# A change to a kernel

A Trainium2 kernel in raw Bass. Each change is traced through the code before it is run; then its result is given, and at the end why.

## The inputs

From the reference program:

~~~python
kernel_name = 'mk_dlrm_tower_d1_rec_r8_524a89'
~~~

The reference program's inputs, by name, type and shape:

~~~text
dense_ctx: float32 [512, 16]
ids: int32 [512, 39]
tbl_0: float32 [1250, 16]
tbl_1: float32 [1250, 16]
tbl_2: float32 [125000, 16]
tbl_3: float32 [1250, 16]
tbl_4: float32 [1250, 16]
tbl_5: float32 [125000, 16]
tbl_6: float32 [125000, 16]
tbl_7: float32 [12500, 16]
tbl_8: float32 [125000, 16]
tbl_9: float32 [1000, 16]
tbl_10: float32 [1000, 16]
tbl_11: float32 [125000, 16]
tbl_12: float32 [1000, 16]
tbl_13: float32 [1250, 16]
tbl_14: float32 [1000, 16]
tbl_15: float32 [12500, 16]
tbl_16: float32 [1250, 16]
tbl_17: float32 [125000, 16]
tbl_18: float32 [1000, 16]
tbl_19: float32 [12500, 16]
tbl_20: float32 [12500, 16]
tbl_21: float32 [12500, 16]
tbl_22: float32 [1000, 16]
tbl_23: float32 [12500, 16]
tbl_24: float32 [12500, 16]
tbl_25: float32 [1000, 16]
tbl_26: float32 [12500, 16]
tbl_27: float32 [1000, 16]
tbl_28: float32 [125000, 16]
tbl_29: float32 [1000, 16]
tbl_30: float32 [1000, 16]
tbl_31: float32 [1250, 16]
tbl_32: float32 [1000, 16]
tbl_33: float32 [1250, 16]
tbl_34: float32 [12500, 16]
tbl_35: float32 [1250, 16]
tbl_36: float32 [1250, 16]
tbl_37: float32 [1000, 16]
tbl_38: float32 [12500, 16]
W_top1: float32 [400, 512]
b_top1: float32 [512]
W_top2: float32 [512, 256]
b_top2: float32 [256]
W_top3: float32 [256, 1]
L0_rec_w0: float32 [1521, 128]
L0_rec_w1: float32 [4992, 128]
L0_rec_w2: float32 [4992, 128]
L0_rec_b0: float32 [128]
L0_rec_b1: float32 [128]
L0_rec_b2: float32 [128]
~~~

## The kernel

This version passes the check below.

~~~python
import concourse.bass as bass
import numpy as np
from concourse import mybir
from contextlib import ExitStack
FIELDS = 39
EMB = 16
BATCH = 512
UNITS = 128
TOP1, TOP2 = 512, 256
CB = 32
CHUNKS = BATCH // CB
ROWS = CB * EMB
COLS = 128
TILES = ROWS // COLS
GATHERS = 10
SLOT_FIELDS = 128 // CB
LAST_SLOTS = FIELDS * CB - (GATHERS - 1) * 128
OFFSETS = (FIELDS + 1) // 2
PER_TILE = 128 // FIELDS
PAIR_TILES = -(-OFFSETS // PER_TILE)
PAIR_ROWS = PER_TILE * FIELDS
LAST_PAIR_ROWS = (OFFSETS - PER_TILE * (PAIR_TILES - 1)) * FIELDS
PAIR_OFFSETS = list(range(1, OFFSETS)) + [0]
PAIR_GROUPS = [[0, 1], [2, 3], [4, 5], [6]]
NP = len(PAIR_GROUPS)
SCRATCH_FIELDS = FIELDS + 5 * SLOT_FIELDS
DMA_SCRATCH = 4096
PER_BANK = 4
A_BANKS = 4
BANKS = -(-FIELDS // PER_BANK)
D_BANKS = BANKS - A_BANKS
A_FIELDS = A_BANKS * PER_BANK
D_FIELDS = FIELDS - A_FIELDS
A_RING, D_RING = 2, 3
SUMS = 4
PATTERN = ["D", "A", "D", "D", "A", "D", "A", "D", "D", "A"]
JOBS = []
for _it in range(CHUNKS + 1):
    JOBS += [(1, _it, _q) for _q in range(TILES)] if _it < CHUNKS else []
    JOBS += [(2, _it - 1, _q) for _q in range(TILES)] if _it else []
NJ = len(JOBS)
JOB_AT = {j: n for n, j in enumerate(JOBS)}
def step_at(it, q):
    return JOB_AT[(1, it, q) if q < TILES else (2, it - 1, q - TILES)]
FINISHES = [(0, 0, None, None), (0, 1, (1, 1), (1, 16)), (1, 0, (step_at(1, 0), 3), (step_at(1, 1), 3))]
for _it in range(1, CHUNKS + 1):
    if _it >= 2:
        _q = 0 if _it < CHUNKS else TILES
        FINISHES.append((2, _it - 2, (step_at(_it, _q), 3), (step_at(_it, _q + 1), 3)))
    if _it < CHUNKS - 1:
        FINISHES.append((0, _it + 1, (step_at(_it, 3), 3), (step_at(_it, 4), 3)))
    if _it < CHUNKS:
        FINISHES.append((1, _it, (step_at(_it, 4), 3), (step_at(_it, 5), 3)))
FINISHES.append((2, CHUNKS - 1, None, None))
FINISH_NO = {(k, c): f for f, (k, c, _, _) in enumerate(FINISHES)}
NORMS = [([(0, 0)], None, None, None), ([(0, 1)], (2, 0), (2, 0), (2, 4)),
         ([(1, 0)], (step_at(1, 1), 7), (step_at(1, 1), 3), (step_at(1, 2), 2))]
for _it in range(1, CHUNKS + 1):
    _items = [(0, _it + 1)] if _it < CHUNKS - 1 else []
    _items += [(1, _it)] if _it < CHUNKS else []
    _items += [(2, _it - 2)] if _it >= 2 else []
    NORMS.append((_items, (step_at(_it, 5), 7), (step_at(_it, 5), 3), (step_at(_it, 6), 2)))
NORMS.append(([(2, CHUNKS - 1)], None, None, None))
NORM_NO = {item: b for b, (items, _, _, _) in enumerate(NORMS) for item in items}
PAIRS_AT, PAIR_MATMULS_AT = {}, {}
for _c in range(1, CHUNKS):
    _it = _c - 1
    if _it == 0:
        _made = [(0, 3), (0, 8), (0, 13), (0, 18)]
        _summed = {(1, 0): [0, 1, 2, 3, 4, 5, 6]}
    else:
        _first = (step_at(_it, 0), 5) if _it == 1 else (step_at(_it - 1, 7), 12)
        _made = [_first, (step_at(_it, 0), 12), (step_at(_it, 1), 12), (step_at(_it, 2), 12)]
        _summed = {(step_at(_it, 1), 1): [0], (step_at(_it, 1), 4): [1], (step_at(_it, 1), 8): [2],
                   (step_at(_it, 2), 1): [3], (step_at(_it, 2), 4): [4], (step_at(_it, 2), 8): [5],
                   (step_at(_it, 3), 1): [6]}
    PAIRS_AT.update({at: (_c, p) for p, at in enumerate(_made)})
    PAIR_MATMULS_AT.update({at: (_c, tiles) for at, tiles in _summed.items()})
TURNS_AT = {((0, 8) if _c == 1 else (step_at(_c - 1, 3), 2)): _c for _c in range(1, CHUNKS)}
TURN_COPIES_AT = {((1, 0) if _c == 1 else (step_at(_c - 1, 3), 1)): _c for _c in range(1, CHUNKS)}
W2_PARTS = [(0, 7), (7, 14), (14, 21), (21, 27), (27, 33), (33, 39)]
W1_PARTS = [(0, 16), (16, 28), (28, 39)]
FEATURE_AT = [0, BATCH, 2 * BATCH + CB]
def cin_kernel(nc, idx_in, base_in, table, ctx_t, w0a, w0b, w1, w2, b0, b1, b2,
               w_top1, b_top1, w_top2, b_top2, w_top3, out):
    f32, f32r, i32 = mybir.dt.float32, mybir.dt.float32r, mybir.dt.int32
    ALU, ACT, AX = mybir.AluOpType, mybir.ActivationFunctionType, mybir.AxisListType
    F32_MAX = float(np.finfo(np.float32).max)
    scratch = nc.dram_tensor("x_scratch", [CHUNKS, SCRATCH_FIELDS * CB, EMB], f32, kind="Internal").ap()
    with ExitStack() as ctx:
        def sb(name, shape, dt=f32):
            return ctx.enter_context(nc.sbuf_tensor(name, shape, dt))
        def pb(name):
            return ctx.enter_context(nc.psum_tensor(name, [128, 512], f32))
        def sem(name):
            return ctx.enter_context(nc.semaphore(name))
        ids_sb = sb("ids_sb", [128, CHUNKS * GATHERS], i32)
        base_sb = sb("base_sb", [128, GATHERS], i32)
        idx = sb("idx", [128, 2, GATHERS], i32)
        gathered = sb("gathered", [128, 2, GATHERS, EMB])
        x_pairs = sb("x_pairs", [128, PAIR_TILES + 1, ROWS])
        x_rot = x_pairs[:, 0:PAIR_TILES, :]
        x_rep = x_pairs[:, PAIR_TILES, :]
        z0 = sb("z0", [128, PAIR_TILES, ROWS])
        w0_sb = sb("w0_sb", [128, PAIR_TILES, UNITS])
        w0b_sb = sb("w0b_sb", [128, PAIR_TILES, UNITS])
        ones = sb("ones", [128, 128])
        identity = sb("identity", [128, 128])
        w_raw = {k: sb(f"w{k}_raw", [128, FIELDS, UNITS]) for k in (1, 2)}
        w_hi = {k: sb(f"w{k}_hi", [128, FIELDS, UNITS], f32r) for k in (1, 2)}
        w_lo = {k: sb(f"w{k}_lo", [128, FIELDS, UNITS], f32r) for k in (1, 2)}
        t = sb("t", [128, 3, ROWS])
        squares = sb("squares", [128, ROWS])
        dsum = sb("dsum", [128, 3, CB])
        ssq = sb("ssq", [128, 3, CB])
        root = sb("root", [128, 3, CB])
        r = sb("r", [128, 3, CB])
        h = sb("h", [128, FEATURE_AT[2] + BATCH])
        prev = sb("prev", [128, 2, ROWS])
        prev_hi = {k: sb(f"prev{k}_hi", [128, 2, ROWS], f32r) for k in (1, 2)}
        prev_lo = {k: sb(f"prev{k}_lo", [128, 2, ROWS], f32r) for k in (1, 2)}
        x_col = sb("x_col", [128, 3, TILES, FIELDS + 1])
        sums = sb("sums", [128, SUMS, PER_BANK, UNITS])
        scaled = sb("scaled", [128, A_BANKS - 1, PER_BANK, UNITS])
        bias = sb("bias", [128, 3])
        top3_sb = sb("top3_sb", [128, TOP2 // 128])
        btop1_sb = sb("btop1_sb", [128, TOP1 // 128])
        btop2_sb = sb("btop2_sb", [128, TOP2 // 128])
        y_sb = sb("y_sb", [1, BATCH])
        top1_sb = w_raw[1][:, 0:12, :].rearrange("p (k a) u -> p k (a u)", k=3)
        top1c_sb = w_raw[1][0:EMB, 12:16, :].rearrange("p a u -> p (a u)")
        ctx_sb = w_raw[1][0:EMB, 16:20, :].rearrange("p a u -> p (a u)")
        top2_sb = w_raw[1][:, 20:28, :].rearrange("p (k a) u -> p k (a u)", k=TOP1 // 128)
        h1 = w_raw[2][:, 0:16, :].rearrange("p (k a) u -> p k (a u)", k=TOP1 // 128)
        h2 = w_raw[2][:, 16:24, :].rearrange("p (k a) u -> p k (a u)", k=TOP2 // 128)
        bank_a = [pb(f"bank_a{n}") for n in range(A_RING)]
        bank_d = [pb(f"bank_d{n}") for n in range(D_RING)]
        acc0 = pb("acc0")
        turned = pb("turned")
        small = pb("small")
        norm2 = small[:, 0:3 * CB]
        x_turned = small[:, 3 * CB:3 * CB + TILES * (FIELDS + 1)]
        ids_loaded = sem("ids_loaded")
        idx_made = sem("idx_made")
        gather_done = sem("gather_done")
        scratch_stored = sem("scratch_stored")
        pairs_loaded = [sem(f"pairs_loaded{p}") for p in range(NP)]
        w0_loaded = sem("w0_loaded")
        w0_folded = sem("w0_folded")
        bias_loaded = sem("bias_loaded")
        w_loaded = {k: sem(f"w{k}_loaded") for k in (1, 2)}
        w_hi_made = {k: sem(f"w{k}_hi_made") for k in (1, 2)}
        w_lo_made = {k: sem(f"w{k}_lo_made") for k in (1, 2)}
        ones_made = sem("ones_made")
        identity_made = sem("identity_made")
        pairs_made = sem("pairs_made")
        pairs_summed = sem("pairs_summed")
        x_turn_done = sem("x_turn_done")
        x_col_made = sem("x_col_made")
        a_ready = sem("a_ready")
        a_scaled = sem("a_scaled")
        a_added = sem("a_added")
        d_ready = sem("d_ready")
        d_added = sem("d_added")
        merged = sem("merged")
        turn_done = sem("turn_done")
        biased = sem("biased")
        squared = sem("squared")
        values_summed = sem("values_summed")
        squares_summed = sem("squares_summed")
        norm_done = sem("norm_done")
        root_done = sem("root_done")
        r_step = sem("r_step")
        h_ready = sem("h_ready")
        prev_made = {k: sem(f"prev{k}_made") for k in (1, 2)}
        prev_hi_made = {k: sem(f"prev{k}_hi_made") for k in (1, 2)}
        prev_lo_made = {k: sem(f"prev{k}_lo_made") for k in (1, 2)}
        top_loaded = sem("top_loaded")
        top_bias_loaded = sem("top_bias_loaded")
        h1_ps = sem("h1_ps")
        h1_done = sem("h1_done")
        h2_ps = sem("h2_ps")
        h2_done = sem("h2_done")
        y_ps = sem("y_ps")
        y_done = sem("y_done")
        y_stored = sem("y_stored")
        PAIR_LOADS = [sum(PER_TILE * g[0] + kk < OFFSETS for kk in range(PER_TILE)) + (PER_TILE if g[0] == 0 else 0)
                      for g in PAIR_GROUPS]
        R_STEPS = 4
        def d_fields_of(d):
            return min(PER_BANK, D_FIELDS - d * PER_BANK)
        def d_count(n, d):
            return n * D_FIELDS + min(PER_BANK * (d + 1), D_FIELDS)
        def x_of(c, q, m):
            return x_col[:, c % 3, q, m:m + 1]
        def bdim(ap):
            return ap.rearrange("p (b e) -> p b e", e=EMB)
        def feature_columns(items):
            k, c = items[0]
            first = h[:, FEATURE_AT[k] + c * CB:FEATURE_AT[k] + (c + 1) * CB]
            ats = [FEATURE_AT[k] + c * CB for k, c in items]
            steps = {b - a for a, b in zip(ats, ats[1:])} or {CB}
            assert len(steps) == 1
            return bass.AP(first.tensor, first.offset, [first.ap[0], [steps.pop(), len(items)], [1, CB]])
        block = ctx.enter_context(nc.Block())
        @block.gpsimd
        def _(pool):
            def make_rows(c):
                nc.gpsimd.tensor_tensor(out=idx[:, c % 2, :], in0=ids_sb[:, c * GATHERS:(c + 1) * GATHERS],
                                        in1=base_sb[:, :], op=ALU.add).then_inc(idx_made, 1)
            def start_chunk(c):
                if c >= 1:
                    pool.wait_ge(gather_done, c * 16 * GATHERS)
                if c >= 2:
                    pool.wait_ge(scratch_stored, (c - 1) * 48)
                pool.wait_ge(idx_made, c + 1)
                if c + 1 < CHUNKS:
                    make_rows(c + 1)
            def gather(c, j):
                n = 128 if j < GATHERS - 1 else LAST_SLOTS
                nc.gpsimd.indirect_dma_start(
                    out=gathered[0:n, c % 2, j, :], out_offset=None, in_=table[:, :],
                    in_offset=bass.IndirectOffsetOnAxis(ap=idx[0:n, c % 2, j:j + 1], axis=0)
                ).then_inc(gather_done, 16)
            def add_bank(n, a):
                pool.wait_ge(a_scaled, A_BANKS * n + a + 1)
                if a > 1:
                    pool.wait_ge(a_added, A_BANKS * n + a - 1)
                nc.gpsimd.tensor_tensor(out=sums[:, n % SUMS, :, :], in0=sums[:, n % SUMS, :, :],
                                        in1=scaled[:, a - 1, :, :], op=ALU.add).then_inc(a_added, 1)
            def halve(n):
                pool.wait_ge(a_added, A_BANKS * n + A_BANKS - 1)
                nc.gpsimd.tensor_tensor(out=sums[:, n % SUMS, 0:2, :], in0=sums[:, n % SUMS, 0:2, :],
                                        in1=sums[:, n % SUMS, 2:4, :], op=ALU.add).then_inc(a_added, 1)
            def low(k, c):
                pool.wait_ge(prev_hi_made[k], c + 1)
                nc.gpsimd.tensor_tensor(out=prev_lo[k][:, c % 2, :], in0=prev[:, k - 1, :],
                                        in1=prev_hi[k][:, c % 2, :].bitcast(f32),
                                        op=ALU.subtract).then_inc(prev_lo_made[k], 1)
            pool.wait_ge(ids_loaded, 32)
            make_rows(0)
            start_chunk(0)
            for j in range(GATHERS):
                gather(0, j)
            nc.gpsimd.memset(ones[:, :], 1.0).then_inc(ones_made, 1)
            pool.wait_ge(ones_made, 1)
            nc.gpsimd.affine_select(out=identity[:, :], in_=ones[:, :], pattern=[[-1, 128]], base=0,
                                    channel_multiplier=1, compare_op=ALU.is_equal,
                                    fill=0.0).then_inc(identity_made, 1)
            start_chunk(1)
            for j in range(GATHERS):
                gather(1, j)
            low(1, 0)
            for a in range(1, A_BANKS):
                add_bank(0, a)
            halve(0)
            for n in range(NJ):
                k, c, q = JOBS[n]
                it, place = (c, q) if k == 1 else (c + 1, q + TILES)
                lows = [(k + 1, c) for items, _, _, at in NORMS if at and at[0] == n for k, c in items if k < 2]
                per_step = 3 if it == 0 else 2
                first = place * per_step if it + 2 < CHUNKS else GATHERS
                if it + 2 < CHUNKS and place == 0:
                    start_chunk(it + 2)
                for a in range(1, A_BANKS):
                    if n + 1 < NJ:
                        add_bank(n + 1, a)
                    if a <= per_step and first + a - 1 < GATHERS:
                        gather(it + 2, first + a - 1)
                    if a == A_BANKS - 1 and lows:
                        low(*lows[0])
                if n + 1 < NJ:
                    halve(n + 1)
                for item in lows[1:]:
                    low(*item)
        @block.sync
        def _(sp):
            def store_chunk(c):
                g = gathered[:, c % 2, :, :]
                dst = scratch[c, :, :]
                full = (GATHERS - 1) * 128
                sp.wait_ge(gather_done, (c + 1) * 16 * GATHERS)
                sp.dma_start(dst[0:full, :].rearrange("(j p) e -> p j e", p=128),
                             g[:, 0:GATHERS - 1, :]).then_inc(scratch_stored, 16)
                sp.dma_start(dst[full:full + LAST_SLOTS, :].rearrange("(j p) e -> p j e", p=LAST_SLOTS),
                             g[0:LAST_SLOTS, GATHERS - 1:GATHERS, :]).then_inc(scratch_stored, 16)
                sp.dma_start(dst[FIELDS * CB:SCRATCH_FIELDS * CB, :].rearrange("(j p) e -> p j e", p=128),
                             g[:, 0:5, :]).then_inc(scratch_stored, 16)
            def load_pairs(c, p):
                rows = scratch[c, :, :].rearrange("(m b) e -> m (b e)", b=CB)
                tiles = PAIR_GROUPS[p]
                for kk in range(PER_TILE):
                    at = slice(kk * FIELDS, (kk + 1) * FIELDS)
                    if p == 0:
                        sp.dma_start(x_rep[at, :], rows[0:FIELDS, :]).then_inc(pairs_loaded[p], 16)
                    offsets = [PAIR_OFFSETS[PER_TILE * i + kk] for i in tiles if PER_TILE * i + kk < OFFSETS]
                    if offsets:
                        first = rows[offsets[0]:offsets[0] + FIELDS, :]
                        window = bass.AP(first.tensor, first.offset,
                                         [[ROWS, FIELDS], [PER_TILE * ROWS, len(offsets)], [1, ROWS]])
                        sp.dma_start(x_rot[at, tiles[0]:tiles[0] + len(offsets), :],
                                     window).then_inc(pairs_loaded[p], 16)
            sp.dma_start(ids_sb[:, :], idx_in).then_inc(ids_loaded, 16)
            sp.dma_start(base_sb[:, :], base_in).then_inc(ids_loaded, 16)
            store_chunk(0)
            for c in range(CHUNKS):
                sp.wait_ge(scratch_stored, (c + 1) * 48)
                if c:
                    sp.wait_ge(pairs_made, c * NP)
                    sp.wait_ge(x_turn_done, c)
                for p in range(NP):
                    load_pairs(c, p)
                if c + 1 < CHUNKS:
                    store_chunk(c + 1)
                if c == 2:
                    sp.wait_ge(w_lo_made[1], len(W1_PARTS))
                    sp.wait_ge(w_lo_made[2], len(W2_PARTS))
                    sp.dma_start(top1c_sb, w_top1[3 * 128:3 * 128 + EMB, :]).then_inc(top_loaded, 16)
                    sp.dma_start(ctx_sb, ctx_t).then_inc(top_loaded, 16)
                    sp.dma_start(top1_sb, w_top1[0:3 * 128, :].rearrange("(k p) n -> p k n", p=128)
                                 ).then_inc(top_loaded, 16)
                    sp.dma_start(top2_sb, w_top2.rearrange("(k p) n -> p k n", p=128)).then_inc(top_loaded, 16)
            sp.wait_ge(y_done, 1)
            sp.dma_start(out, y_sb[:, :]).then_inc(y_stored, 16)
            sp.wait_ge(y_stored, 16)
        @block.scalar
        def _(act):
            def split_high(k, part, lo, hi):
                act.wait_ge(w_loaded[k], 16 * (part + 1))
                nc.scalar.activation(w_hi[k][:, lo:hi, :], w_raw[k][:, lo:hi, :], ACT.Copy).then_inc(w_hi_made[k], 1)
            def scale_bank(n, a):
                k, c, q = JOBS[n]
                at = A_BANKS * n + a
                act.wait_ge(a_ready, at + 1)
                if a == 0:
                    if n >= SUMS:
                        act.wait_ge(turn_done, n - SUMS + 1)
                    to = sums[:, n % SUMS, :, :]
                else:
                    if n >= 1:
                        act.wait_ge(a_added, A_BANKS * (n - 1) + a)
                    to = scaled[:, a - 1, :, :]
                for i in range(PER_BANK):
                    op = nc.scalar.activation(to[:, i, :], bank_a[at % A_RING][:, i * UNITS:(i + 1) * UNITS], ACT.Copy,
                                              scale=x_of(c, q, a * PER_BANK + i))
                op.then_inc(a_scaled, 1)
            def copy_x(c):
                act.wait_ge(x_turn_done, c + 1)
                if c >= 3:
                    act.wait_ge(d_added, d_count(JOB_AT[2, c - 3, TILES - 1], D_BANKS - 1))
                nc.scalar.activation(x_col[:, c % 3, :, :], x_turned.rearrange("p (q m) -> p q m", m=FIELDS + 1),
                                     ACT.Copy).then_inc(x_col_made, 1)
            def finish(k, c):
                f = FINISH_NO[k, c]
                if k == 0:
                    act.wait_ge(pairs_summed, c + 1)
                else:
                    act.wait_ge(turn_done, JOB_AT[k, c, TILES - 1] + 1)
                ps = acc0 if k == 0 else turned
                if c:
                    if k < 2:
                        act.wait_ge(prev_made[k + 1], c)
                    else:
                        act.wait_ge(values_summed, FINISH_NO[k, c - 1] + 1)
                nc.scalar.activation(t[:, k, :], ps[:, :], ACT.Identity, bias=bias[:, k:k + 1]).then_inc(biased, 1)
                if f:
                    act.wait_ge(squares_summed, f)
                nc.scalar.activation(squares[:, :], ps[:, :], ACT.Square, bias=bias[:, k:k + 1]).then_inc(squared, 1)
            def roots(b):
                ks = [k for k, _ in NORMS[b][0]]
                act.wait_ge(norm_done, b + 1)
                if b:
                    act.wait_ge(r_step, b * R_STEPS)
                nc.scalar.activation(root[:, ks[0]:ks[-1] + 1, :],
                                     norm2[:, ks[0] * CB:(ks[-1] + 1) * CB].rearrange("p (k b) -> p k b", b=CB),
                                     ACT.Sqrt).then_inc(root_done, 1)
            def high(k, c):
                act.wait_ge(prev_made[k], c + 1)
                nc.scalar.activation(prev_hi[k][:, c % 2, :], prev[:, k - 1, :],
                                     ACT.Copy).then_inc(prev_hi_made[k], 1)
            act.dma_start(w0_sb[0:PAIR_ROWS, :, :], w0a).then_inc(w0_loaded, 16)
            act.dma_start(w0b_sb[0:PAIR_ROWS, :, :], w0b).then_inc(w0_loaded, 16)
            for k, b in enumerate((b0, b1, b2)):
                act.dma_start(bias[:, k:k + 1], b).then_inc(bias_loaded, 16)
            for part, (lo, hi) in enumerate(W1_PARTS):
                if part:
                    act.wait_ge(w_loaded[1], 16 * part)
                act.dma_start(w_raw[1][:, lo:hi, :], w1[:, lo:hi, :]).then_inc(w_loaded[1], 16)
            for part, (lo, hi) in enumerate(W1_PARTS):
                split_high(1, part, lo, hi)
            act.wait_ge(pairs_loaded[NP - 1], PAIR_LOADS[NP - 1] * 16)
            act.dma_start(top3_sb[:, :], w_top3).then_inc(top_bias_loaded, 16)
            act.dma_start(btop1_sb[:, :], b_top1).then_inc(top_bias_loaded, 16)
            act.dma_start(btop2_sb[:, :], b_top2).then_inc(top_bias_loaded, 16)
            act.dma_start(w_raw[2][:, 0:W2_PARTS[0][1], :], w2[:, 0:W2_PARTS[0][1], :]).then_inc(w_loaded[2], 16)
            act.wait_ge(bias_loaded, 48)
            copy_x(0)
            finish(0, 0)
            roots(0)
            high(1, 0)
            for a in range(A_BANKS):
                scale_bank(0, a)
            for n in range(NJ):
                highs = [(k + 1, c) for items, _, _, at in NORMS if at and at[0] == n for k, c in items if k < 2]
                if n < len(W2_PARTS):
                    lo, hi = W2_PARTS[n]
                    split_high(2, n, lo, hi)
                    if n + 1 < len(W2_PARTS):
                        lo, hi = W2_PARTS[n + 1]
                        act.dma_start(w_raw[2][:, lo:hi, :], w2[:, lo:hi, :]).then_inc(w_loaded[2], 16)
                for a in range(A_BANKS):
                    if n + 1 < NJ:
                        scale_bank(n + 1, a)
                    if (n, a) in TURN_COPIES_AT:
                        copy_x(TURN_COPIES_AT[n, a])
                    for b, (_, _, at, _) in enumerate(NORMS):
                        if at == (n, a):
                            roots(b)
                    for k, c, at, _ in FINISHES:
                        if at == (n, a):
                            finish(k, c)
                    if a >= 2 and a - 2 < len(highs):
                        high(*highs[a - 2])
            finish(2, CHUNKS - 1)
            roots(len(NORMS) - 1)
            act.wait_ge(top_bias_loaded, 3 * 16)
            tops = [acc0, bank_a[0], bank_a[1], bank_d[0]]
            for n in range(TOP1 // 128):
                act.wait_ge(h1_ps, n + 1)
                nc.scalar.activation(h1[:, n, :], tops[n][:, :], ACT.Relu,
                                     bias=btop1_sb[:, n:n + 1]).then_inc(h1_done, 1)
            for n in range(TOP2 // 128):
                act.wait_ge(h2_ps, n + 1)
                nc.scalar.activation(h2[:, n, :], bank_d[1 + n][:, :], ACT.Relu,
                                     bias=btop2_sb[:, n:n + 1]).then_inc(h2_done, 1)
            act.wait_ge(y_ps, 1)
            nc.scalar.copy(y_sb[:, :], turned[0:1, :]).then_inc(y_done, 1)
        @block.tensor
        def _(pe):
            def three_terms(bank, k, c, q, m, count):
                at = slice(q * COLS, (q + 1) * COLS)
                lo, hi = prev_lo[k][:, c % 2, at], prev_hi[k][:, c % 2, at]
                to = bank[:, 0:count * UNITS]
                w_h = w_hi[k][:, m:m + count, :].rearrange("p m u -> p (m u)")
                w_l = w_lo[k][:, m:m + count, :].rearrange("p m u -> p (m u)")
                nc.tensor.matmul(to, lo, w_h, start=True, stop=False)
                nc.tensor.matmul(to, hi, w_l, start=False, stop=False)
                return nc.tensor.matmul(to, hi, w_h, start=False, stop=True)
            def bank_for_act(n, a):
                k, c, q = JOBS[n]
                at = A_BANKS * n + a
                if n == 0:
                    m = a * PER_BANK
                    pe.wait_ge(w_lo_made[1], 1 + sum(m >= lo for lo, _ in W1_PARTS[1:]))
                if (k, c, q) == (2, 0, 0) and a == 0:
                    pe.wait_ge(w_lo_made[2], len(W2_PARTS))
                if q == 0 and a == 0:
                    pe.wait_ge(prev_lo_made[k], c + 1)
                if at >= A_RING:
                    pe.wait_ge(a_scaled, at - A_RING + 1)
                three_terms(bank_a[at % A_RING], k, c, q, a * PER_BANK, PER_BANK).then_inc(a_ready, 1)
            def bank_for_dve(n, d):
                k, c, q = JOBS[n]
                at = D_BANKS * n + d
                if n == 0:
                    pe.wait_ge(w_lo_made[1], len(W1_PARTS))
                if at >= D_RING:
                    pe.wait_ge(d_added, d_count(*divmod(at - D_RING, D_BANKS)))
                three_terms(bank_d[at % D_RING], k, c, q, A_FIELDS + d * PER_BANK,
                            d_fields_of(d)).then_inc(d_ready, 1)
            def turn_sums(n):
                k, c, q = JOBS[n]
                pe.wait_ge(merged, n + 1)
                if q == 0 and n >= TILES:
                    k, c, _ = JOBS[n - 1]
                    pe.wait_ge(squared, FINISH_NO[k, c] + 1)
                nc.tensor.transpose(turned[:, q * COLS:(q + 1) * COLS], sums[:, n % SUMS, 0, :],
                                    identity[:, :]).then_inc(turn_done, 1)
            def turn_x(c):
                pe.wait_ge(pairs_loaded[0], (c + 1) * PAIR_LOADS[0] * 16)
                if c:
                    pe.wait_ge(x_col_made, c)
                if begun["norms"]:
                    pe.wait_ge(r_step, begun["norms"] * R_STEPS)
                begun["turns"] += 1
                for q in range(TILES):
                    op = nc.tensor.transpose(x_turned[:, q * (FIELDS + 1):(q + 1) * (FIELDS + 1)],
                                             x_rep[0:FIELDS + 1, q * COLS:(q + 1) * COLS],
                                             identity[0:FIELDS + 1, 0:FIELDS + 1])
                op.then_inc(x_turn_done, 1)
            def pair_matmul(c, tile):
                group = [p for p in range(NP) if tile in PAIR_GROUPS[p]][0]
                if tile == 0 and c:
                    pe.wait_ge(squared, FINISH_NO[0, c - 1] + 1)
                if tile == PAIR_GROUPS[group][0]:
                    pe.wait_ge(pairs_made, c * NP + group + 1)
                rows = LAST_PAIR_ROWS if tile == PAIR_TILES - 1 else PAIR_ROWS
                mm = nc.tensor.matmul(acc0[:, :], w0_sb[0:rows, tile, :], z0[0:rows, tile, :],
                                      start=(tile == 0), stop=(tile == PAIR_TILES - 1))
                if tile == PAIR_TILES - 1:
                    mm.then_inc(pairs_summed, 1)
            def norms(b):
                items = NORMS[b][0]
                ks = [k for k, _ in items]
                pe.wait_ge(squares_summed, max(FINISH_NO[item] for item in items) + 1)
                if b:
                    pe.wait_ge(r_step, b * R_STEPS)
                pe.wait_ge(x_col_made, begun["turns"])
                begun["norms"] += 1
                nc.tensor.matmul(norm2[:, ks[0] * CB:(ks[-1] + 1) * CB], ones[:, :],
                                 ssq[:, ks[0]:ks[-1] + 1, :].rearrange("p k b -> p (k b)"),
                                 start=True, stop=True).then_inc(norm_done, 1)
            begun = {"turns": 0, "norms": 0}
            pe.wait_ge(identity_made, 1)
            turn_x(0)
            pe.wait_ge(w0_folded, 2)
            for tile in range(PAIR_TILES):
                pair_matmul(0, tile)
            norms(0)
            for a in range(A_BANKS):
                bank_for_act(0, a)
            for n in range(NJ):
                d = a = 0
                for place, whose in enumerate(PATTERN):
                    if whose == "D":
                        bank_for_dve(n, d)
                        d += 1
                    else:
                        if n + 1 < NJ:
                            bank_for_act(n + 1, a)
                        a += 1
                    if place == 5 and n:
                        turn_sums(n - 1)
                    if (n, place) in TURNS_AT:
                        turn_x(TURNS_AT[n, place])
                    if (n, place) in PAIR_MATMULS_AT:
                        c, tiles = PAIR_MATMULS_AT[n, place]
                        for tile in tiles:
                            pair_matmul(c, tile)
                    for b, (_, at, _, _) in enumerate(NORMS):
                        if at == (n, place):
                            norms(b)
            N1, N2 = TOP1 // 128, TOP2 // 128
            tops = [acc0, bank_a[0], bank_a[1], bank_d[0]]
            feats = [(top1c_sb, ctx_sb)] + \
                    [(top1_sb[:, k, :], h[:, FEATURE_AT[k]:FEATURE_AT[k] + BATCH]) for k in range(3)]
            def top1(n, k):
                w, x = feats[k]
                return nc.tensor.matmul(tops[n][:, :], w[:, n * 128:(n + 1) * 128], x, start=(k == 0), stop=(k == 3))
            pe.wait_ge(top_loaded, 4 * 16)
            pe.wait_ge(h_ready, len(NORMS) - 2)
            pe.wait_ge(a_scaled, A_BANKS * NJ)
            pe.wait_ge(squared, FINISH_NO[0, CHUNKS - 1] + 1)
            for n in range(2):
                for k in range(3):
                    top1(n, k)
            turn_sums(NJ - 1)
            for k in range(3):
                top1(2, k)
            norms(len(NORMS) - 1)
            pe.wait_ge(d_added, NJ * D_FIELDS)
            for k in range(3):
                top1(3, k)
            pe.wait_ge(h_ready, len(NORMS))
            for n in range(N1):
                top1(n, 3).then_inc(h1_ps, 1)
            pe.wait_ge(top_bias_loaded, 3 * 16)
            for k in range(N1):
                pe.wait_ge(h1_done, k + 1)
                for n in range(N2):
                    mm = nc.tensor.matmul(bank_d[1 + n][:, :], top2_sb[:, k, n * 128:(n + 1) * 128], h1[:, k, :],
                                          start=(k == 0), stop=(k == N1 - 1))
                    if k == N1 - 1:
                        mm.then_inc(h2_ps, 1)
            for k in range(N2):
                pe.wait_ge(h2_done, k + 1)
                mm = nc.tensor.matmul(turned[0:1, :], top3_sb[:, k:k + 1], h2[:, k, :],
                                      start=(k == 0), stop=(k == N2 - 1))
            mm.then_inc(y_ps, 1)
        @block.vector
        def _(dve):
            def split_low(k, part, lo, hi):
                dve.wait_ge(w_hi_made[k], part + 1)
                nc.vector.tensor_tensor(out=w_lo[k][:, lo:hi, :], in0=w_raw[k][:, lo:hi, :],
                                        in1=w_hi[k][:, lo:hi, :].bitcast(f32),
                                        op=ALU.subtract).then_inc(w_lo_made[k], 1)
            def make_pairs(c, p):
                tiles = PAIR_GROUPS[p]
                count = len(tiles)
                dve.wait_ge(pairs_loaded[p], (c + 1) * (PAIR_LOADS[p] * 16))
                if c and p == 0:
                    dve.wait_ge(pairs_summed, c)
                rows = LAST_PAIR_ROWS if tiles[-1] == PAIR_TILES - 1 else PAIR_ROWS
                nc.vector.tensor_tensor(out=z0[0:rows, tiles[0]:tiles[0] + count, :],
                                        in0=x_rep[0:rows, :].unsqueeze(1).to_broadcast([rows, count, ROWS]),
                                        in1=x_rot[0:rows, tiles[0]:tiles[0] + count, :],
                                        op=ALU.mult).then_inc(pairs_made, 1)
            def add_field(n, u):
                k, c, q = JOBS[n]
                d, i = divmod(u, PER_BANK)
                at = n * D_FIELDS + u
                if i == 0:
                    dve.wait_ge(d_ready, D_BANKS * n + d + 1)
                if u < 2:
                    dve.wait_ge(a_added, A_BANKS * (n + 1))
                else:
                    dve.wait_ge(d_added, at - 1)
                total = sums[:, n % SUMS, u % 2, :]
                nc.vector.scalar_tensor_tensor(
                    out=total, in0=bank_d[(D_BANKS * n + d) % D_RING][:, i * UNITS:(i + 1) * UNITS],
                    scalar=x_of(c, q, A_FIELDS + u), in1=total, op0=ALU.mult, op1=ALU.add).then_inc(d_added, 1)
            def merge(n):
                dve.wait_ge(d_added, (n + 1) * D_FIELDS)
                nc.vector.tensor_tensor(out=sums[:, n % SUMS, 0, :], in0=sums[:, n % SUMS, 0, :],
                                        in1=sums[:, n % SUMS, 1, :], op=ALU.add).then_inc(merged, 1)
            def sum_values(k, c):
                dve.wait_ge(biased, FINISH_NO[k, c] + 1)
                nc.vector.tensor_reduce(dsum[:, k, :], bdim(t[:, k, :]), AX.X, ALU.add).then_inc(values_summed, 1)
            def sum_squares(k, c):
                dve.wait_ge(squared, FINISH_NO[k, c] + 1)
                nc.vector.tensor_reduce(ssq[:, k, :], bdim(squares[:, :]), AX.X, ALU.add).then_inc(squares_summed, 1)
            def span_of(b):
                ks = [k for k, _ in NORMS[b][0]]
                return slice(ks[0], ks[-1] + 1)
            def reciprocal_step(b, step):
                s = span_of(b)
                if step == 0:
                    dve.wait_ge(root_done, b + 1)
                    nc.vector.reciprocal(r[:, s, :], root[:, s, :]).then_inc(r_step, 1)
                    return
                dve.wait_ge(r_step, b * R_STEPS + step)
                if step == 1:
                    sq = norm2[:, s.start * CB:s.stop * CB].rearrange("p (k b) -> p k b", b=CB)
                    nc.vector.scalar_tensor_tensor(out=root[:, s, :], in0=sq, scalar=F32_MAX, in1=r[:, s, :],
                                                   op0=ALU.min, op1=ALU.mult).then_inc(r_step, 1)
                if step == 2:
                    nc.vector.scalar_tensor_tensor(out=root[:, s, :], in0=root[:, s, :], scalar=-0.5, in1=r[:, s, :],
                                                   op0=ALU.mult, op1=ALU.mult).then_inc(r_step, 1)
                if step == 3:
                    nc.vector.scalar_tensor_tensor(out=r[:, s, :], in0=root[:, s, :], scalar=1.5, in1=r[:, s, :],
                                                   op0=ALU.add, op1=ALU.mult).then_inc(r_step, 1)
            def features(b):
                s = span_of(b)
                dve.wait_ge(r_step, (b + 1) * R_STEPS)
                dve.wait_ge(values_summed, max(FINISH_NO[item] for item in NORMS[b][0]) + 1)
                nc.vector.tensor_tensor(out=feature_columns(NORMS[b][0]), in0=r[:, s, :], in1=dsum[:, s, :],
                                        op=ALU.mult).then_inc(h_ready, 1)
            def make_prev(b, k, c):
                dve.wait_ge(r_step, (b + 1) * R_STEPS)
                if c:
                    dve.wait_ge(prev_lo_made[k], c)
                if c >= 2:
                    dve.wait_ge(d_ready, D_BANKS * (JOB_AT[k, c - 2, TILES - 1] + 1))
                nc.vector.tensor_tensor(out=bdim(prev[:, k - 1, :]), in0=bdim(t[:, k - 1, :]),
                                        in1=r[:, k - 1, :].unsqueeze(2).to_broadcast([128, CB, EMB]),
                                        op=ALU.mult).then_inc(prev_made[k], 1)
            dve.wait_ge(w0_loaded, 32)
            full = slice(0, PAIR_TILES - 1)
            nc.vector.tensor_tensor(out=w0_sb[0:PAIR_ROWS, full, :], in0=w0_sb[0:PAIR_ROWS, full, :],
                                    in1=w0b_sb[0:PAIR_ROWS, full, :], op=ALU.add).then_inc(w0_folded, 1)
            last = PAIR_TILES - 1
            nc.vector.tensor_tensor(out=w0_sb[0:FIELDS, last, :], in0=w0_sb[0:FIELDS, last, :],
                                    in1=w0b_sb[0:FIELDS, last, :], op=ALU.add).then_inc(w0_folded, 1)
            for part, (lo, hi) in enumerate(W1_PARTS):
                split_low(1, part, lo, hi)
            for p in range(NP):
                make_pairs(0, p)
            sum_values(0, 0)
            sum_squares(0, 0)
            for step in range(R_STEPS):
                reciprocal_step(0, step)
            make_prev(0, 1, 0)
            features(0)
            for n in range(NJ):
                for u in range(D_FIELDS):
                    add_field(n, u)
                    if u == 1 and n:
                        merge(n - 1)
                    for b, (items, _, _, at) in enumerate(NORMS):
                        if at and at[0] == n:
                            since = u - at[1]
                            if since in (0, 1, 2, 3):
                                reciprocal_step(b, since)
                            prevs = [(k + 1, c) for k, c in items if k < 2]
                            if since in (4, 6) and since // 2 - 2 < len(prevs):
                                make_prev(b, *prevs[since // 2 - 2])
                            if since == 5:
                                features(b)
                    for k, c, _, at in FINISHES:
                        if at == (n, u):
                            sum_values(k, c)
                        if at and at == (n, u - 3):
                            sum_squares(k, c)
                    if (n, u) in PAIRS_AT:
                        make_pairs(*PAIRS_AT[n, u])
                    if u == 20 and n < len(W2_PARTS):
                        split_low(2, n, *W2_PARTS[n])
            merge(NJ - 1)
            sum_values(2, CHUNKS - 1)
            sum_squares(2, CHUNKS - 1)
            for step in range(R_STEPS):
                reciprocal_step(len(NORMS) - 1, step)
            features(len(NORMS) - 1)
def kernel(**inputs):
    import concourse.bacc as bacc
    from concourse.bass_utils import run_bass_kernel_spmd
    def lay(a):
        return np.ascontiguousarray(a)
    tables = [np.asarray(inputs[f"tbl_{f}"]) for f in range(FIELDS)]
    starts = np.concatenate([[0], np.cumsum([a.shape[0] for a in tables])])[:FIELDS].astype(np.int32)
    slot_fields = GATHERS * SLOT_FIELDS
    def slots(a):
        a = a.reshape(CHUNKS, CB, FIELDS).transpose(0, 2, 1)
        a = np.concatenate([a, np.zeros((CHUNKS, slot_fields - FIELDS, CB), a.dtype)], axis=1)
        a = a.reshape(CHUNKS, GATHERS, SLOT_FIELDS * CB)
        return lay(a.transpose(2, 0, 1).reshape(128, CHUNKS * GATHERS))
    order_a = np.zeros((PAIR_ROWS, PAIR_TILES), np.int64)
    order_b = np.zeros((PAIR_ROWS, PAIR_TILES), np.int64)
    for n, k in enumerate(PAIR_OFFSETS):
        for i in range(FIELDS):
            j = (i + k) % FIELDS
            at = (n % PER_TILE * FIELDS + i, n // PER_TILE)
            order_a[at], order_b[at] = i * FIELDS + j, j * FIELDS + i
    w0 = np.asarray(inputs["L0_rec_w0"])
    def units_first(w):
        return lay(w.reshape(FIELDS, UNITS, UNITS).transpose(1, 0, 2))
    arrays = {
        "ids": slots(np.asarray(inputs["ids"])),
        "bases": lay(slots(np.broadcast_to(starts, (BATCH, FIELDS)))[:, 0:GATHERS]),
        "table": lay(np.concatenate(tables, axis=0)),
        "ctx_t": lay(np.asarray(inputs["dense_ctx"]).T),
        "w0a": lay(w0[order_a]),
        "w0b": lay(w0[order_b]),
        "w1": units_first(np.asarray(inputs["L0_rec_w1"])),
        "w2": units_first(np.asarray(inputs["L0_rec_w2"])),
        "b0": lay(np.asarray(inputs["L0_rec_b0"]).reshape(UNITS, 1)),
        "b1": lay(np.asarray(inputs["L0_rec_b1"]).reshape(UNITS, 1)),
        "b2": lay(np.asarray(inputs["L0_rec_b2"]).reshape(UNITS, 1)),
        "w_top1": lay(inputs["W_top1"]),
        "b_top1": lay(np.asarray(inputs["b_top1"]).reshape(TOP1 // 128, 128).T),
        "w_top2": lay(inputs["W_top2"]),
        "b_top2": lay(np.asarray(inputs["b_top2"]).reshape(TOP2 // 128, 128).T),
        "w_top3": lay(np.asarray(inputs["W_top3"]).reshape(TOP2 // 128, 128).T),
    }
    nc = bacc.Bacc("TRN2", target_bir_lowering=False, num_devices=1, dynamic_dma_scratch_size=DMA_SCRATCH)
    args = [nc.dram_tensor(f"in_{name}", a.shape, mybir.dt.from_np(a.dtype), kind="ExternalInput").ap()
            for name, a in arrays.items()]
    args.append(nc.dram_tensor("scores", (1, BATCH), mybir.dt.float32, kind="ExternalOutput").ap())
    cin_kernel(nc, *args)
    got = run_bass_kernel_spmd(nc, [{f"in_{name}": a for name, a in arrays.items()}], core_ids=[0])
    return got.results[0]["scores"].reshape(BATCH, 1)
~~~

## The check

Each version is built for the chip and then run in the instruction-level simulator with its race detector on. The run must end, and the outputs must be finite and agree with the reference within bounds. A version can fail by a data race, a semaphore race, a deadlock, NaN or inf, wrong values, a read of memory that it has not written, or a refusal by the build. The simulator fills memory that was never written with NaN and refuses most reads of bytes that still belong to an earlier tile.

## Change 1, to the kernel above

~~~diff
--- before.py
+++ after.py
@@ -32,7 +32,8 @@
 A_FIELDS = A_BANKS * PER_BANK
 D_FIELDS = FIELDS - A_FIELDS
 A_RING, D_RING = 2, 3
-SUMS = 4
+SUMS = 5
+LEAD = 6
 PATTERN = ["D", "A", "D", "D", "A", "D", "A", "D", "D", "A"]
 JOBS = []
 for _it in range(CHUNKS + 1):
@@ -42,22 +43,23 @@
 JOB_AT = {j: n for n, j in enumerate(JOBS)}
 def step_at(it, q):
     return JOB_AT[(1, it, q) if q < TILES else (2, it - 1, q - TILES)]
-FINISHES = [(0, 0, None, None), (0, 1, (1, 1), (1, 16)), (1, 0, (step_at(1, 0), 3), (step_at(1, 1), 3))]
+FINISHES = [(0, 0, None, None), (0, 1, (1, 0), (1, 5)), (1, 0, (step_at(1, 0), 3), (step_at(1, 1), 3))]
 for _it in range(1, CHUNKS + 1):
     if _it >= 2:
         _q = 0 if _it < CHUNKS else TILES
         FINISHES.append((2, _it - 2, (step_at(_it, _q), 3), (step_at(_it, _q + 1), 3)))
     if _it < CHUNKS - 1:
-        FINISHES.append((0, _it + 1, (step_at(_it, 3), 3), (step_at(_it, 4), 3)))
+        FINISHES.append((0, _it + 1, (step_at(_it, 3), 0), (step_at(_it, 3), 14)))
     if _it < CHUNKS:
         FINISHES.append((1, _it, (step_at(_it, 4), 3), (step_at(_it, 5), 3)))
 FINISHES.append((2, CHUNKS - 1, None, None))
 FINISH_NO = {(k, c): f for f, (k, c, _, _) in enumerate(FINISHES)}
-NORMS = [([(0, 0)], None, None, None), ([(0, 1)], (2, 0), (2, 0), (2, 4)),
+NORMS = [([(0, 0)], None, None, None), ([(0, 1)], (1, 6), (1, 2), (1, 16)),
          ([(1, 0)], (step_at(1, 1), 7), (step_at(1, 1), 3), (step_at(1, 2), 2))]
 for _it in range(1, CHUNKS + 1):
-    _items = [(0, _it + 1)] if _it < CHUNKS - 1 else []
-    _items += [(1, _it)] if _it < CHUNKS else []
+    if _it < CHUNKS - 1:
+        NORMS.append(([(0, _it + 1)], (step_at(_it, 4), 1), (step_at(_it, 4), 0), (step_at(_it, 4), 6)))
+    _items = [(1, _it)] if _it < CHUNKS else []
     _items += [(2, _it - 2)] if _it >= 2 else []
     NORMS.append((_items, (step_at(_it, 5), 7), (step_at(_it, 5), 3), (step_at(_it, 6), 2)))
 NORMS.append(([(2, CHUNKS - 1)], None, None, None))
@@ -66,18 +68,18 @@
 for _c in range(1, CHUNKS):
     _it = _c - 1
     if _it == 0:
-        _made = [(0, 3), (0, 8), (0, 13), (0, 18)]
-        _summed = {(1, 0): [0, 1, 2, 3, 4, 5, 6]}
+        _made = [(0, 1), (0, 6), (0, 11), (0, 16)]
+        _summed = {(0, 5): [0, 1], (0, 7): [2, 3], (0, 9): [4, 5], (1, 0): [6]}
     else:
-        _first = (step_at(_it, 0), 5) if _it == 1 else (step_at(_it - 1, 7), 12)
-        _made = [_first, (step_at(_it, 0), 12), (step_at(_it, 1), 12), (step_at(_it, 2), 12)]
-        _summed = {(step_at(_it, 1), 1): [0], (step_at(_it, 1), 4): [1], (step_at(_it, 1), 8): [2],
-                   (step_at(_it, 2), 1): [3], (step_at(_it, 2), 4): [4], (step_at(_it, 2), 8): [5],
-                   (step_at(_it, 3), 1): [6]}
+        _first = (step_at(_it, 0), 2) if _it == 1 else (step_at(_it - 1, 7), 12)
+        _made = [_first, (step_at(_it, 0), 12), (step_at(_it, 1), 12), (step_at(_it, 2), 5)]
+        _summed = {(step_at(_it, 0), 5): [0], (step_at(_it, 0), 8): [1], (step_at(_it, 1), 1): [2],
+                   (step_at(_it, 1), 4): [3], (step_at(_it, 2), 1): [4], (step_at(_it, 2), 4): [5],
+                   (step_at(_it, 2), 8): [6]}
     PAIRS_AT.update({at: (_c, p) for p, at in enumerate(_made)})
     PAIR_MATMULS_AT.update({at: (_c, tiles) for at, tiles in _summed.items()})
-TURNS_AT = {((0, 8) if _c == 1 else (step_at(_c - 1, 3), 2)): _c for _c in range(1, CHUNKS)}
-TURN_COPIES_AT = {((1, 0) if _c == 1 else (step_at(_c - 1, 3), 1)): _c for _c in range(1, CHUNKS)}
+TURNS_AT = {((0, 4) if _c == 1 else (step_at(_c - 1, 3), 2)): _c for _c in range(1, CHUNKS)}
+TURN_COPIES_AT = {((0, 2) if _c == 1 else (step_at(_c - 1, 3), 1)): _c for _c in range(1, CHUNKS)}
 W2_PARTS = [(0, 7), (7, 14), (14, 21), (21, 27), (27, 33), (33, 39)]
 W1_PARTS = [(0, 16), (16, 28), (28, 39)]
 FEATURE_AT = [0, BATCH, 2 * BATCH + CB]
@@ -222,12 +224,17 @@
                     out=gathered[0:n, c % 2, j, :], out_offset=None, in_=table[:, :],
                     in_offset=bass.IndirectOffsetOnAxis(ap=idx[0:n, c % 2, j:j + 1], axis=0)
                 ).then_inc(gather_done, 16)
-            def add_bank(n, a):
-                pool.wait_ge(a_scaled, A_BANKS * n + a + 1)
+            def add_bank(at):
+                n, a = divmod(at, A_BANKS)
+                if n >= NJ or a == 0:
+                    return
+                pool.wait_ge(a_scaled, at + 1)
                 if a > 1:
                     pool.wait_ge(a_added, A_BANKS * n + a - 1)
                 nc.gpsimd.tensor_tensor(out=sums[:, n % SUMS, :, :], in0=sums[:, n % SUMS, :, :],
                                         in1=scaled[:, a - 1, :, :], op=ALU.add).then_inc(a_added, 1)
+                if a == A_BANKS - 1:
+                    halve(n)
             def halve(n):
                 pool.wait_ge(a_added, A_BANKS * n + A_BANKS - 1)
                 nc.gpsimd.tensor_tensor(out=sums[:, n % SUMS, 0:2, :], in0=sums[:, n % SUMS, 0:2, :],
@@ -251,9 +258,8 @@
             for j in range(GATHERS):
                 gather(1, j)
             low(1, 0)
-            for a in range(1, A_BANKS):
-                add_bank(0, a)
-            halve(0)
+            for at in range(LEAD):
+                add_bank(at)
             for n in range(NJ):
                 k, c, q = JOBS[n]
                 it, place = (c, q) if k == 1 else (c + 1, q + TILES)
@@ -262,17 +268,12 @@
                 first = place * per_step if it + 2 < CHUNKS else GATHERS
                 if it + 2 < CHUNKS and place == 0:
                     start_chunk(it + 2)
-                for a in range(1, A_BANKS):
-                    if n + 1 < NJ:
-                        add_bank(n + 1, a)
-                    if a <= per_step and first + a - 1 < GATHERS:
+                for a in range(A_BANKS):
+                    add_bank(A_BANKS * n + LEAD + a)
+                    if 1 <= a <= per_step and first + a - 1 < GATHERS:
                         gather(it + 2, first + a - 1)
-                    if a == A_BANKS - 1 and lows:
-                        low(*lows[0])
-                if n + 1 < NJ:
-                    halve(n + 1)
-                for item in lows[1:]:
-                    low(*item)
+                    if a >= 2 and a - 2 < len(lows):
+                        low(*lows[a - 2])
         @block.sync
         def _(sp):
             def store_chunk(c):
@@ -328,9 +329,11 @@
             def split_high(k, part, lo, hi):
                 act.wait_ge(w_loaded[k], 16 * (part + 1))
                 nc.scalar.activation(w_hi[k][:, lo:hi, :], w_raw[k][:, lo:hi, :], ACT.Copy).then_inc(w_hi_made[k], 1)
-            def scale_bank(n, a):
+            def scale_bank(at):
+                n, a = divmod(at, A_BANKS)
+                if n >= NJ:
+                    return
                 k, c, q = JOBS[n]
-                at = A_BANKS * n + a
                 act.wait_ge(a_ready, at + 1)
                 if a == 0:
                     if n >= SUMS:
@@ -398,8 +401,8 @@
             finish(0, 0)
             roots(0)
             high(1, 0)
-            for a in range(A_BANKS):
-                scale_bank(0, a)
+            for at in range(LEAD):
+                scale_bank(at)
             for n in range(NJ):
                 highs = [(k + 1, c) for items, _, _, at in NORMS if at and at[0] == n for k, c in items if k < 2]
                 if n < len(W2_PARTS):
@@ -409,8 +412,7 @@
                         lo, hi = W2_PARTS[n + 1]
                         act.dma_start(w_raw[2][:, lo:hi, :], w2[:, lo:hi, :]).then_inc(w_loaded[2], 16)
                 for a in range(A_BANKS):
-                    if n + 1 < NJ:
-                        scale_bank(n + 1, a)
+                    scale_bank(A_BANKS * n + LEAD + a)
                     if (n, a) in TURN_COPIES_AT:
                         copy_x(TURN_COPIES_AT[n, a])
                     for b, (_, _, at, _) in enumerate(NORMS):
@@ -419,8 +421,8 @@
                     for k, c, at, _ in FINISHES:
                         if at == (n, a):
                             finish(k, c)
-                    if a >= 2 and a - 2 < len(highs):
-                        high(*highs[a - 2])
+                    if a >= 1 and a - 1 < len(highs):
+                        high(*highs[a - 1])
             finish(2, CHUNKS - 1)
             roots(len(NORMS) - 1)
             act.wait_ge(top_bias_loaded, 3 * 16)
@@ -446,9 +448,11 @@
                 nc.tensor.matmul(to, lo, w_h, start=True, stop=False)
                 nc.tensor.matmul(to, hi, w_l, start=False, stop=False)
                 return nc.tensor.matmul(to, hi, w_h, start=False, stop=True)
-            def bank_for_act(n, a):
+            def bank_for_act(at):
+                n, a = divmod(at, A_BANKS)
+                if n >= NJ:
+                    return
                 k, c, q = JOBS[n]
-                at = A_BANKS * n + a
                 if n == 0:
                     m = a * PER_BANK
                     pe.wait_ge(w_lo_made[1], 1 + sum(m >= lo for lo, _ in W1_PARTS[1:]))
@@ -517,8 +521,8 @@
             for tile in range(PAIR_TILES):
                 pair_matmul(0, tile)
             norms(0)
-            for a in range(A_BANKS):
-                bank_for_act(0, a)
+            for at in range(LEAD):
+                bank_for_act(at)
             for n in range(NJ):
                 d = a = 0
                 for place, whose in enumerate(PATTERN):
@@ -526,8 +530,7 @@
                         bank_for_dve(n, d)
                         d += 1
                     else:
-                        if n + 1 < NJ:
-                            bank_for_act(n + 1, a)
+                        bank_for_act(A_BANKS * n + LEAD + a)
                         a += 1
                     if place == 5 and n:
                         turn_sums(n - 1)
~~~

### Trace

1. Hunks in order.
- Constants: `SUMS = 5` enlarges `sums`; `LEAD = 6` is a new A-bank lead.
- `FINISHES`: moves (0,1) and every later (0,c). This touches `t`, `squares`, `biased` and `squared`.
- `NORMS`: entry 1 moves to `(1, 6), (1, 2), (1, 16)`. Each (0,_it+1) becomes its own entry, touching `norm2`, `root`, `r`, `h_ready`.
- Pair tables: earlier `make_pairs`, pair matmuls, `turn_x(1)`, `copy_x(1)`. These touch `z0`, `acc0`, `small`, `x_col`.
- Pool: `add_bank(at)` now calls `halve`; lows go at a=2 and a=3.
- ACT: `scale_bank(at)`; the highs move from a>=2 to a>=1.
- PE: `bank_for_act(at)` with LEAD, on the `bank_a` ring of two.

2. Tables. FIELDS=39 gives BANKS=10, D_BANKS=6, D_FIELDS=23 and TILES=4, with 16 chunks. NJ=128. For _it>=1, step_at(_it,q)=4+8(_it-1)+q. The new `step_at(_it, 4)` is used only for _it<15, so no key is missing. FINISHES runs (0,0), (0,1), (1,0), (0,2), (1,1), (2,0)..., and ACT meets them at (1,0), (4,3), (7,0), (8,3), (12,3), so the numbering matches execution. NORMS: b=1 in step 1, b=2 in steps 5/6, b=3 at 8, b=4 at 9/10; the order is kept.

3. Space. `sums` grows from 8192 to 10240 bytes per partition. A sum of all the tensors gives about 217,636 bytes. The 224 KiB less the 4096 bytes of DMA scratch is 225,280, which leaves over 7 KiB. There is no new operand kind, so nothing here stops the build.

4. Does a slot of `sums` get overwritten too early? In step n at a=2, ACT scales (n+2, 0) and waits `turn_done >= n+2-5+1 = n-2`. That is turn_sums(n-3), issued by PE at place 5 of step n-2. With five slots the previous user of slot (n+2)%5 is job n-3, exactly the one awaited. `scaled` is held by `a_added, A_BANKS * (n - 1) + a`, the matching add. Both are ordered.

5. A-bank ring. PE at step n writes at=4n+6..4n+9, at places 1, 4, 6, 9. `pe.wait_ge(a_scaled, at - A_RING + 1)` at place 9 needs a_scaled>=4n+8, so index 4n+7 must be scaled; ACT does that in step n at a=1. At place 1 of step n+1 it needs 4n+9, that is index 4n+8, scaled by ACT at a=2 of step n. The ring works only while ACT passes each a-slot.

6. Step 0. DVE makes the chunk-1 pairs at u=1, 6, 11, 16, where the last needs D bank 4 at place 7. PE pair matmuls at places 5, 7, 9 need groups 0, 1, 2, made at u=1, 6, 11 from D banks 0, 1, 2, issued at places 0, 2, 3. Tile 6 at (1,0) needs group 3. `turn_x(1)` at place 4 waits pairs_loaded, x_col_made 1 and r_step 4, all available. ACT `copy_x(1)` at (0,2) follows it: scale indices 6 and 7 need only PE places 1 and 4, and index 8 needs place 6, after the turn. Step 0 ends.

7. Step 1, finish(0,1). On ACT, a=0: scale index 10 (PE place 1), then `finish` waits `pairs_summed` 2, given by PE at (1,0). DVE sums values at (1,5) and squares at (1,8). PE norms(1) at place 6 waits squares_summed 2; DVE u=8 needs D bank 2, place 3, so this is reached and norm_done becomes 2.

8. Who takes the root, and when, against `high`? ACT's loop reads `for b, (_, _, at, _) in enumerate(NORMS)`, so roots(1) is at (1,2). The high list is `highs = [(k + 1, c) for items, _, _, at in NORMS if at and at[0] == n ...]`. It takes the fourth field, (1,16), so at n=1 highs=[(1,1)]. The new test `if a >= 1 and a - 1 < len(highs)` issues high(1,1) at a=1, one slot before roots(1).

9. What does high(1,1) await? `act.wait_ge(prev_made[k], c + 1)` with k=1, c=1 is prev_made[1]>=2. The first increment is make_prev(0,1,0) in the prologue. The second is make_prev(1,1,1), on DVE at u=16+4=20 of step 1. Before it, DVE issues reciprocal_step(1,0) at u=16: `dve.wait_ge(root_done, b + 1)`, that is root_done>=2. The only incrementer of root_done is `roots`. roots(0) gave 1, and roots(1) stands behind high(1,1) in ACT's own stream.

10. Can anything break the circle? ACT's instruction stream is in order; the Trainium skill's PSUM page calls the ScalarE queue strict FIFO, and the wait precedes roots(1) in the block. DVE cannot pass u=16. No other instruction increments prev_made[1] or root_done. The circle is ACT high(1,1) -> DVE make_prev -> DVE reciprocal -> ACT roots(1), on every schedule. PE later stops too: at (2,1) it wants a_scaled 13, index 12, which ACT would scale at (1,2).

11. Do the other norms share it? b=2: roots (5,3), prev in step 6; the root is first. b=3: roots (8,0), high at (8,1), root first. b=4: roots (9,3), high in step 10. Only b=1 is crossed. In the old table roots were at (2,0) and high at a=2.

12. Is something met sooner? `small` is shared by the turns and norms: turn_x(1) waits `r_step` for begun norms, norms(1) waits `x_col_made` 2, so PE and its readers in that bank are ordered. ACT's squares write waits squares_summed 1. Pool in step 0 adds indices 6, 7, 9, each behind `a_scaled`, and `halve` behind a_added. `acc0` matmuls for chunk 1 wait squared 1, after both ACT reads of it. No race or unwritten read shows before step 1.

13. Weighing: the wait in step 9 can never be met, whatever the timing, and it lies early in the run at n=1. Nothing found ahead of it fails. The forecast is a hang, with ACT stuck at high(1,1) and DVE at reciprocal_step(1,0).

Verdict before the run: it deadlocks (chance of passing: 2 in 100).

### Result

The version deadlocked.

~~~text
DeadlockException: Deadlock detected!
simulate(): machine quiescent with 51 timeline(s) still parked — deadlock:
  core 0 I-11923: parked on SemWait { wait: SyncWait { sync_type: semaphore, id: 135, ant_name: Some("root_done"), wait_mode: sem_ge_imm, wait_value: Some(2), wait_reg: None }, receive_overhead_ns: 7 }
  core 0 I-174: parked on SemWait { wait: SyncWait { sync_type: semaphore, id: 140, ant_name: Some("prev1_hi_made"), wait_mode: sem_ge_imm, wait_value: Some(2), wait_reg: None }, receive_overhead_ns: 35 }
  core 0 I-1986: parked on SemWait { wait: SyncWait { sync_type: semaphore, id: 102, ant_name: Some("gather_done"), wait_mode: sem_ge_imm, wait_value: Some(480), wait_reg: None }, receive_overhead_ns: 0 }
[cut]
~~~

## Trying a fix

Steps 8 to 10 found it: I-11923, parked on `root_done` 2, is step 9's `reciprocal_step(1, 0)`, and I-174's `prev1_hi_made` 2 awaits `high(1, 1)`. `roots(1)` must come first. Returning `high` to a=2 would put `high(2, 0)` behind index 32, which needs it.

~~~diff
--- before.py
+++ after.py
@@ -55,5 +55,5 @@
 FINISHES.append((2, CHUNKS - 1, None, None))
 FINISH_NO = {(k, c): f for f, (k, c, _, _) in enumerate(FINISHES)}
-NORMS = [([(0, 0)], None, None, None), ([(0, 1)], (1, 6), (1, 2), (1, 16)),
+NORMS = [([(0, 0)], None, None, None), ([(0, 1)], (1, 6), (1, 1), (1, 16)),
          ([(1, 0)], (step_at(1, 1), 7), (step_at(1, 1), 3), (step_at(1, 2), 2))]
 for _it in range(1, CHUNKS + 1):
~~~

At (1, 1) ACT now runs `roots(1)` before `high(1, 1)`. Its `norm_done` 2 comes from PE place 6, where index 12 needs only index 10 scaled, done at (1, 0). DVE then reaches u=20; PE place 9 needs index 11, scaled before the roots. No count or space changes. The risk is a race or stall in the later steps that the hang hid; the waits traced there close, so a pass is likely. Chance of passing: 86 in 100.

The patched version passed the check.

The run confirms that the deadlock is gone and that no second fault lay behind it in the simulator; the patched version was not run on a chip. The patch cures the fault: `roots(1)` now stands ahead of `high(1, 1)` on ACT. It gives up only the scaling of index 12 ahead of that root. Delaying `high(1, 1)` alone to (1,2) would also open the circle.

## Why change 1 failed

An unmet wait holds everything behind it in one engine's stream, so an instruction that supplies a result has to precede every wait there that depends on that result. The rule comes from the code's semaphores and the run. Before the change `roots(1)` at (2,0) preceded the high at (2,2). The hang-debugging page of the Trainium skill lists unsatisfiable waits as a cause of hangs, so a chip would hang too (not run).

The trace in hindsight. The forecast was right, by the real cause. Steps 8 and 9 decided it: the order of `high(1,1)` and `roots(1)`, and what DVE wants before `make_prev`.

One statement is false. Step 2 says "For _it>=1, step_at(_it,q)=4+8(_it-1)+q". At `_it`=16 only q of 4 or more is used, and the value is 120+q, so `step_at(16, 5)` is 125, not 129. The conclusion about missing keys stands.

The A-ring indices of step 5 and PE's later stop at (2,1) in step 10 hold. The trace named no second fault, and the run of the patched version showed none.

To carry over. When two schedule tables place work on one in-order engine and a slot offset moves, compare, for the first special-case entry as well as the regular ones, the slot of each instruction that waits on another engine's result with the slot of the instruction that this result itself depends on.
